# A change to a kernel

A Trainium2 kernel in Tile for eight cores. Each change is traced through the code before it is run; then its result is given, and at the end why.

## The inputs

From the reference program:

~~~python
kernel_name = 'mk_xattn_ffn_d1_seqx_r2_6a3d5d'
~~~

The reference program's inputs, by name, type and shape, before any split over the cores:

~~~text
x: bfloat16 [2, 2048, 512]
ctx_1024: bfloat16 [2, 128, 512]
L0_xattn_Wq: bfloat16 [512, 512]
L0_xattn_Wk: bfloat16 [512, 512]
L0_xattn_Wv: bfloat16 [512, 512]
L0_xattn_Wo: bfloat16 [512, 512]
L0_xattn_gq: bfloat16 [32]
L0_xattn_bq: bfloat16 [32]
L0_xattn_gk: bfloat16 [32]
L0_xattn_bk: bfloat16 [32]
L0_ffn_Win: bfloat16 [512, 64]
L0_ffn_bin_: bfloat16 [64]
L0_ffn_W1: bfloat16 [64, 16]
L0_ffn_b1: bfloat16 [64, 16]
L0_ffn_W2: bfloat16 [64, 16]
L0_ffn_b2: bfloat16 [64]
L0_ffn_Wout: bfloat16 [64, 512]
L0_ffn_bout: bfloat16 [512]
~~~

## The kernel

This version passes the check below.

~~~python
import concourse.bass as bass
import concourse.tile as tile
from concourse import mybir
from concourse.libnrt import PhysicalAddress
from concourse.replica_groups import get_dma_mask_from_physical, logical_to_physical_core_id
BF = mybir.dt.bfloat16
F32 = mybir.dt.float32
ACT = mybir.ActivationFunctionType
ALU = mybir.AluOpType
AX = mybir.AxisListType
ENG = mybir.EngineType
D = 512
H = 16
HD = 32
KV = 128
M = 64
NT = 4
EPS = 1e-5
SCALE = 1.0 / float(HD) ** 0.5
BOUND = 30.0
ORDER = (
    "n10 cT consts na0 n11 cTe rl0 rx0 k ke na1 rl1 kc n30 ksq xT0 rx1 n12 n31 kv na2 n13 xT1 xTe0 gp kln kex "
    "xTe1 kn na3 kb q0 rl2 qh0 rx2 gpp fpp qe0 g4 nm2 n32 fpe gc q1 tm fpw gb vv tme fl vve qe1 c0 cs sq0 cse "
    "c1 xT2 sq1 v0 ln0 xTe2 ex0 kt kte v1 q2 cb vb qn0 ln1 ec qe2 n33 xT3 s0b s0a flp xTe3 sd ex1 e0b wt c2 "
    "sa0 flx q3 sq2 v2 wte qn1 sae0 vx av0b e0a qe3 r0b s1b s1a o0b ww sa2 ln2 av0a sa1 wwe sae2 sa3 c3 r0a "
    "e1b wwb sae1 av1b ex2 sae3 qn2 o0a sq3 wi0 e1a oT0 v3 r1b o1b ln3 ex3 oTe0 wi1 fpc s2b s2a e2a av1a sg0 "
    "qn3 r1a sc0 o1a e2b wo0 oT1 av2a fpool s3b s3a bn0 ba0 rsl0 oTe1 r2a x2e0 av2b rsx0 r2b sb0 wo1 sg1 o2a "
    "e3a st0 o2b bn1 oT2 e3b ste0 sc1 av3b h0 wi2 ba1 r3b oTe2 av3a wo2 hh0 x2e1 rsl1 r3a rsx1 g0 sb1 o3b o3a "
    "st1 oT3 gT0 fi0a f0a ste1 bn2 oTe3 ba2 fi0b h1 f0b y0a y0b rsl2 wi3 sg2 hh1 sc2 rsx2 wo3 sb2 x2e2 g1 st2 "
    "bn3 ste2 gT1 ba3 fi1a f1a rsl3 fi1b f1b h2 sg3 y1a y1b rsx3 sc3 fi2a sb3 st3 hh2 x2e3 ste3 g2 gT2 fi2b h3 "
    "fi3b f2a y2a f2b hh3 fi3a y2b g3 gT3 f3a f3b y3a y3b"
).split()
GROUPS = {"near": (1, 2, 3), "far": (4, 5, 6, 7)}
PIECES = [n for n in ORDER if n[0] == "y"]
ON_ACT = frozenset((
    "cTe ke xTe0 xTe1 qe0 qe1 ste0 oTe2 x2e1 sb1 gT0 ste1 oTe3 y0a y0b x2e2 gT1 y1a y1b sb3 ste3 gT2 y2a y2b "
    "gT3 y3b"
).split())
ON_POOL = frozenset((
    "n32 n33 qn1 qn2 qn3"
).split())
ON_F32 = frozenset((
    "xTe2 xTe3 oTe0"
).split())
HALVED = ""
POST = "oT oTe wi wo bn x2e ba rsl rsx sg sc sb st ste h hh g gT fi f y".split()
HEAT = {"": 9, "cT": 5, "k": 4}
def swapped(r):
    return (r & 1) | ((r & 2) << 1) | ((r & 4) >> 1)
def input_shard_spec():
    return {
        "x": ("core_b", ("core_a", "hbm"), None),
        "ctx_1024": ("core_b", None, None),
        "L0_xattn_Wk": (None, ("core_a", "hbm")),
        "L0_xattn_Wv": (None, ("core_a", "hbm")),
    }
def kernel(tc, ins, outs):
    nc = tc.nc
    out = outs[0]
    x = ins["x"]
    ctx = ins["ctx_1024"]
    xt_view = x[:, :, :].rearrange("b (p t) d -> p (b t) d", t=NT)
    out_view = out[:, :, :].rearrange("b (r p t) d -> p (b r) t d", t=NT, p=128)
    from contextlib import ExitStack
    with ExitStack() as es:
        const = es.enter_context(tc.tile_pool(name="const", bufs=1))
        work = es.enter_context(tc.tile_pool(name="work", bufs=NT))
        ps_s = es.enter_context(tc.tile_pool(name="ps_s", bufs=2, space=bass.MemoryType.PSUM))
        ps = es.enter_context(tc.tile_pool(name="ps", bufs=4, space=bass.MemoryType.PSUM))
        recvs = [const.tile([128, 8, NT, D], BF, name=f"recv{i}") for i in range(2)]
        ysends = [const.tile([128, NT, D], BF, name=f"ysend{i}") for i in range(2)]
        knall = const.tile([128, 8, 128], BF, name="knall")
        vall = const.tile([128, 8, 128], BF, name="vall")
        wwall = const.tile([128, 8, M], BF, name="wwall")
        cc = es.enter_context(tc.collective(replica_groups=[list(range(8))],
                                         shared_outs=[r[:] for r in recvs] + [knall[:], vall[:], wwall[:]],
                                         sems=2 * len(PIECES) + 4))
        nc.scalar.preload_act_table_set("natural_log_exp_and_others")
        x_sb = const.tile([128, NT, D], BF, name="x_sb")
        c_sb = const.tile([128, D], BF, name="c_sb")
        wk = const.tile([128, 4, 128], BF, name="wk")
        wq = const.tile([128, 4, D], BF, name="wq")
        wv = const.tile([128, 4, 128], BF, name="wv")
        wo = const.tile([128, 4, D], BF, name="wo")
        win = const.tile([128, 4, M], BF, name="win")
        wout = const.tile([M + 1, D], BF, name="wout")
        gv = const.tile([HD, 3], BF, name="gv")
        fp = const.tile([M, 50], BF, name="fp")
        def wview(n):
            return ins[n][:, :].rearrange("(k p) n -> p k n", p=128)
        nc.sync.dma_start(c_sb[:], ctx[0, :, :])
        nc.sync.dma_start(x_sb[:, 0], xt_view[:, 0])
        nc.sync.dma_start(wk[:], ins["L0_xattn_Wk"][:, :].rearrange("(p k) n -> p k n", k=4))
        nc.sync.dma_start(x_sb[:, 1], xt_view[:, 1])
        nc.sync.dma_start(x_sb[:, 2], xt_view[:, 2])
        for h in range(2):
            nc.sync.dma_start(wq[:, :, h * 256:(h + 1) * 256], wview("L0_xattn_Wq")[:, :, h * 256:(h + 1) * 256])
        nc.sync.dma_start(x_sb[:, 3], xt_view[:, 3])
        for i, n in enumerate(("gq", "gk", "bq")):
            nc.sync.dma_start(gv[:, i:i + 1], ins["L0_xattn_" + n][:].unsqueeze(1))
        nc.sync.dma_start(wv[:], ins["L0_xattn_Wv"][:, :].rearrange("(p k) n -> p k n", k=4))
        ident = const.tile([128, 128], BF, name="ident")
        blk = const.tile([128, 4, HD], BF, name="blk")
        dup = const.tile([M, 2, M], BF, name="dup")
        eye2 = const.tile([128, M], BF, name="eye2")
        mean = const.tile([128, 128], BF, name="mean")
        epst = const.tile([128, 1], F32, name="epst")
        gT4 = const.tile([M + 1, NT, 128], BF, name="gT4")
        zeros = const.tile([128, 128], BF, name="zeros")
        nc.vector.memset(zeros[:], 0.0)
        nc.vector.memset(epst[:], EPS)
        nc.vector.memset(blk[:], 1.0 / HD)
        nc.vector.memset(mean[:], 1.0 / D)
        nc.vector.memset(gT4[M:M + 1, :, :], 1.0)
        with tc.manual_schedule(engines={ENG.Pool}):
            nc.gpsimd.memset(ident[:], 1.0)
            nc.gpsimd.affine_select(out=ident[:], in_=ident[:], pattern=[[-1, 128]], compare_op=ALU.is_equal,
                                    fill=0.0, base=0, channel_multiplier=1)
            nc.gpsimd.affine_select(out=blk[:], in_=blk[:], pattern=[[-HD, 4], [0, HD]], compare_op=ALU.is_ge,
                                    fill=0.0, base=0, channel_multiplier=1)
            nc.gpsimd.affine_select(out=blk[:], in_=blk[:], pattern=[[HD, 4], [0, HD]], compare_op=ALU.is_ge,
                                    fill=0.0, base=HD - 1, channel_multiplier=-1)
            nc.gpsimd.dma_start(fp[:, 0:16], ins["L0_ffn_W1"][:, :])
            nc.gpsimd.dma_start(fp[:, 16:32], ins["L0_ffn_b1"][:, :])
            nc.gpsimd.dma_start(fp[:, 32:48], ins["L0_ffn_W2"][:, :])
            nc.gpsimd.dma_start(fp[:, 48:49], ins["L0_ffn_bin_"][:].unsqueeze(1))
            nc.gpsimd.dma_start(fp[:, 49:50], ins["L0_ffn_b2"][:].unsqueeze(1))
            nc.gpsimd.tensor_copy(dup[:], ident[0:M, 0:M].unsqueeze(1).to_broadcast([M, 2, M]))
            nc.gpsimd.tensor_tensor(eye2[:], ident[:, 0:M], ident[:, M:2 * M], ALU.add)
        blk2 = blk[:].rearrange("p a b -> p (a b)")
        cen = const.tile([128, 128], BF, name="cen")
        one = const.tile([HD, 1], BF, name="one")
        nc.vector.memset(one[:], 1.0)
        warm = ps_s.tile([128, 2, 4, 128], F32, name="warm", tag="s")
        def heat(n):
            for _ in range(n):
                nc.tensor.matmul(warm[:, 0, 0, :], zeros[:], zeros[:],
                                 start=True, stop=True)
        rep = const.tile([HD, 4, HD], BF, name="rep")
        gp = const.tile([HD, 2], BF, name="gp")
        gsq = const.tile([HD, 2], F32, name="gsq")
        gfl = const.tile([HD, 2], BF, name="gfl")
        flag = const.tile([1, 1], mybir.dt.int32, name="flag")
        g4 = const.tile([128, 2], F32, name="g4")
        gc = const.tile([128, 128], BF, name="gc")
        tmat = const.tile([128, 128], BF, name="tmat")
        gbsel = const.tile([128, 4], BF, name="gbsel")
        cT = const.tile([128, 4, 128], BF, name="cT")
        kT = const.tile([128, 128], BF, name="kT")
        kn = const.tile([128, 128], BF, name="kn")
        vloc = const.tile([128, 128], BF, name="vloc")
        kt = const.tile([128, 4, 128], BF, name="kt")
        ec = const.tile([128, H], F32, name="ec")
        vx = const.tile([128, H, HD + 1], BF, name="vx")
        pf = const.tile([128, 25], F32, name="pf")
        bb = const.tile([128, 8], F32, name="bb")
        w1e = const.tile([128, 8, 128], BF, name="w1e")
        nb1e = const.tile([128, 8, 128], BF, name="nb1e")
        w2sel = const.tile([128, 8, 128], BF, name="w2sel")
        nc.vector.memset(w2sel[:], 0.0)
        wb = const.tile([M, 16], F32, name="wb")
        gcon = const.tile([M, 1], F32, name="gcon")
        winc = const.tile([128, 4, M], BF, name="winc")
        mv1 = const.tile([128, NT, 2], F32, name="mv1")
        rs1 = const.tile([128, NT, 1], F32, name="rs1")
        nm1 = const.tile([128, NT, 1], F32, name="nm1")
        sd1 = const.tile([128, NT, 1], F32, name="sd1")
        wchT = const.tile([128, 4, 128], BF, name="wchT")
        wwl = const.tile([128, M], BF, name="wwl")
        out_set = [0]
        P = {}
        S = {}
        def psum(n, shape, dt=F32):
            P[n] = ps.tile(shape, dt, name="p_" + n, tag="m")
            return P[n]
        def sbuf(n, t, shape, dt=BF):
            S[n + t] = work.tile(shape, dt, name=n)
            return S[n + t]
        def evac(n, dst, src):
            if n in ON_ACT:
                nc.scalar.copy(dst, src)
            else:
                nc.vector.tensor_copy(dst, src)
        def transposes(n, en, src, ks):
            mm = en in ON_ACT or en in ON_F32
            p = psum(n, [128, len(ks), 128], F32 if mm else BF)
            for z, k in enumerate(ks):
                blk_k = src[:, k, :] if n == "cT" else src[:, k * 128:(k + 1) * 128]
                if mm:
                    nc.tensor.matmul(p[:, z, :], blk_k, ident[:], start=True, stop=True)
                else:
                    nc.tensor.transpose(p[:, z, :], blk_k, ident[:])
        def proj_T(n, w, rhsT, dts):
            if n not in P:
                psum(n, [128, 4, 128])
            for dt in dts:
                for k in range(4):
                    nc.tensor.matmul(P[n][:, dt, :], w[:, k, dt * 128:(dt + 1) * 128], rhsT[:, k, :],
                                     start=(k == 0), stop=(k == 3))
        def rsqrt_eps(dst, tmp, var):
            nc.scalar.activation(tmp, var, ACT.Ln, bias=epst[0:var.shape[0], 0:1])
            nc.scalar.activation(dst, tmp, ACT.Exp, scale=-0.5)
        def consts():
            nc.vector.tensor_tensor(cen[:], ident[:], blk2, ALU.subtract)
            nc.vector.tensor_copy(rep[:], ident[0:HD, 0:HD].unsqueeze(1).to_broadcast([HD, 4, HD]))
        def gp_():
            nc.vector.tensor_tensor(gp[:, 0:1], gv[:, 0:1], gv[:, 1:2], ALU.mult)
            nc.vector.tensor_tensor(gp[:, 1:2], gv[:, 2:3], gv[:, 1:2], ALU.mult)
        def fl():
            nc.gpsimd.tensor_tensor(gsq[:], gp[:], gp[:], ALU.mult)
            nc.gpsimd.tensor_scalar(gfl[:], gsq[:], BOUND * BOUND / HD, None, ALU.is_gt)
        def flp():
            p = psum("flp", [1, 1])
            for z in range(2):
                nc.tensor.matmul(p[:], one[:], gfl[:, z:z + 1], start=(z == 0), stop=(z == 1))
        def flx():
            nc.vector.tensor_copy(flag[:], P["flp"][:])
        def gpp():
            nc.tensor.matmul(psum("gpp", [128, 2])[:], rep[:].rearrange("p a b -> p (a b)"), gp[:],
                             start=True, stop=True)
        def g4_():
            nc.vector.tensor_copy(g4[:], P["gpp"][:])
        def gc_():
            nc.vector.tensor_scalar(gc[:], cen[:], g4[:, 0:1], None, ALU.mult)
        def gb_():
            nc.vector.tensor_scalar(gbsel[:], blk[:, :, 0], g4[:, 1:2], float(HD), ALU.mult, ALU.mult)
        def tm():
            nc.tensor.matmul(psum("tm", [128, 128])[:], cen[:], gc[:], start=True, stop=True)
        def tme():
            nc.vector.tensor_copy(tmat[:], P["tm"][:])
        def cT_():
            transposes("cT", "cTe", c_sb[:].rearrange("s (p k) -> s k p", k=4), range(4))
        def cTe():
            evac("cTe", cT[:], P["cT"][:])
        def k_():
            p = psum("k", [128, 128])
            for k in range(4):
                nc.tensor.matmul(p[:], wk[:, k, :], cT[:, k, :], start=(k == 0), stop=(k == 3))
        def ke():
            evac("ke", kT[:], P["k"][:])
        def kc():
            nc.tensor.matmul(psum("kc", [128, 128])[:], cen[:], kT[:], start=True, stop=True)
        def ksq():
            nc.scalar.activation(sbuf("sq", "k", [128, 128])[:], P["kc"][:], ACT.Square)
        def kv():
            nc.tensor.matmul(psum("kv", [128, 128])[:], blk2, S["sqk"][:], start=True, stop=True)
        def kln():
            nc.scalar.activation(sbuf("lnv", "k", [128, 128], F32)[:], P["kv"][:], ACT.Ln, bias=epst[:, 0:1])
        def kex():
            nc.scalar.activation(sbuf("rr", "k", [128, 128])[:], S["lnvk"][:], ACT.Exp, scale=-0.5)
        def kn_():
            nc.vector.tensor_tensor(kn[:], P["kc"][:], S["rrk"][:], ALU.mult)
        def share(dst, src, sem):
            inc = cc.remote_dma_broadcast_einops(dst[:], src[:], remote_sem=sem, repeat="R p f -> S p R f")
            cc.wait_inc(sem, inc, acquire=[dst[:]])
        def kb():
            share(knall, kn, cc.sems[2 * len(PIECES) + 1])
            nc.gpsimd.memset(wo[0:1, 0, 0:1], 0.0)
            nc.sync.dma_start(wo[:], wview("L0_xattn_Wo"))
            nc.sync.dma_start(win[:], wview("L0_ffn_Win"))
            nc.sync.dma_start(wout[0:M, :], ins["L0_ffn_Wout"][:, :])
            nc.sync.dma_start(wout[M:M + 1, :], ins["L0_ffn_bout"][:].unsqueeze(0))
        def vb():
            share(vall, vloc, cc.sems[2 * len(PIECES) + 2])
        def kt_():
            nc.tensor.matmul(psum("kt", [128, 2, 2, 128])[:], tmat[:],
                             knall[:].rearrange("p (a r) k -> p a r k", a=2)[:, :, bass.ds(b_pe * 2, 2), :],
                             start=True, stop=True)
        def kte():
            evac("kte", kt[:].rearrange("p (a r) k -> p a r k", a=2), P["kt"][:])
        def cb():
            p = psum("cb", [128, H])
            for dt in range(4):
                nc.tensor.matmul(p[:, dt * 4:dt * 4 + 4], knall[:, bass.ds(b_pe * 2 + dt // 2 * 4 + dt % 2, 1), :].squeeze(1), gbsel[:],
                                 start=True, stop=True)
        def ec_():
            nc.scalar.activation(ec[:], P["cb"][:], ACT.Exp, scale=SCALE)
        def vv():
            p = psum("vv", [128, 128])
            for k in range(4):
                nc.tensor.matmul(p[:], cT[:, k, :], wv[:, k, :], start=(k == 0), stop=(k == 3))
        def vve():
            evac("vve", vloc[:], P["vv"][:])
        def vbatch():
            v_ = vall[:].rearrange("p (a r) (h d) -> p a (r h) d", a=2, d=HD)[:, :, bass.ds(b_dve * 8, 8), :]
            return vx[:].rearrange("p (a j) d -> p a j d", a=2)[:, :, :, 0:HD], v_
        def vx_():
            dst, v_ = vbatch()
            nc.vector.tensor_tensor(dst, v_, ec[:].rearrange("p (a j) -> p a j", a=2).unsqueeze(3).to_broadcast([128, 2, 8, HD]),
                                    ALU.mult)
            nc.vector.tensor_copy(vx[:, :, HD:HD + 1], ec[:].unsqueeze(2))
        def fpp():
            nc.tensor.matmul(psum("fpp", [128, 50])[:], dup[:].rearrange("p a b -> p (a b)"), fp[:],
                             start=True, stop=True)
        def fpe():
            p = P["fpp"]
            nc.vector.tensor_copy(pf[:, 24:25], p[:, 48:49])
            for jj in range(2):
                sl = slice(jj * M, (jj + 1) * M)
                nc.vector.tensor_copy(pf[sl, 0:24].rearrange("p (i j) -> p i j", i=3),
                                      p[sl, 0:48].rearrange("p (i j) -> p i j", i=3)[:, :, jj * 8:jj * 8 + 8])
        def fpw():
            nc.vector.scalar_tensor_tensor(bb[:], pf[:, 0:8], pf[:, 24:25], pf[:, 8:16], ALU.mult, ALU.add)
        def fpc():
            nc.vector.scalar_tensor_tensor(wb[:], fp[:, 0:16], pf[0:M, 24:25], fp[:, 16:32], ALU.mult, ALU.add)
            nc.vector.tensor_tensor(wb[:], wb[:], fp[:, 32:48], ALU.mult)
            nc.vector.tensor_reduce(gcon[:], wb[:], AX.X, ALU.add)
            nc.vector.tensor_tensor(gcon[:], gcon[:], fp[:, 49:50], ALU.add)
        def fpool():
            nc.gpsimd.tensor_copy(w1e[:], pf[:, 0:8].unsqueeze(2).to_broadcast([128, 8, 128]))
            nc.gpsimd.tensor_scalar(nb1e[:], bb[:].unsqueeze(2).to_broadcast([128, 8, 128]), -1.0, 0.0,
                                    ALU.mult, ALU.add)
            nc.gpsimd.tensor_tensor(w2sel[:, :, 0:M], eye2[:].unsqueeze(1).to_broadcast([128, 8, M]),
                                    pf[:, 16:24].unsqueeze(2).to_broadcast([128, 8, M]), ALU.mult)
        def cs_():
            p = psum("cs", [128, M])
            for k in range(4):
                nc.tensor.matmul(p[:], mean[:], win[:, k, :], start=(k == 0), stop=(k == 3))
        def cse():
            nc.vector.tensor_tensor(winc[:], win[:], P["cs"][:].unsqueeze(1).to_broadcast([128, 4, M]), ALU.subtract)
        def wt():
            transposes("wt", "wte", wo[:, bass.ds(pid_pe % 4, 1), :].squeeze(1), range(4))
        def wte():
            evac("wte", wchT[:], P["wt"][:])
        def ww():
            p = psum("ww", [128, M])
            for k in range(4):
                nc.tensor.matmul(p[:], wchT[:, k, :], winc[:, k, :], start=(k == 0), stop=(k == 3))
        def wwe():
            evac("wwe", wwl[:], P["ww"][:])
        def wwb():
            share(wwall, wwl, cc.sems[2 * len(PIECES) + 3])
        def sd():
            nc.gpsimd.tensor_scalar(sd1[:], mv1[:, :, 1:2], EPS, 0.0, ALU.add, ALU.add)
            nc.gpsimd.tensor_tensor(sd1[:], sd1[:], rs1[:], ALU.mult)
        def n1(t, i):
            nc.vector.bn_stats(sbuf("l1st", t, [128, 6], F32)[:], x_sb[:, i, :])
        def na(t, i):
            nc.vector.bn_aggr(mv1[:, i, :], S["l1st" + t][:])
        def rl(t, i):
            j = slice(i, NT if i == 2 else i + 1)
            nc.scalar.activation(rs1[:, j, :], mv1[:, j, 1:2], ACT.Ln, bias=epst[:, 0:1])
        def rx(t, i):
            j = slice(i, NT if i == 2 else i + 1)
            nc.scalar.activation(rs1[:, j, :], rs1[:, j, :], ACT.Exp, scale=-0.5)
        def nm(t, i):
            nc.gpsimd.tensor_tensor(nm1[:, 2:NT, :], mv1[:, 2:NT, 0:1], rs1[:, 2:NT, :], ALU.mult)
            nc.gpsimd.tensor_scalar(nm1[:, 2:NT, :], nm1[:, 2:NT, :], -1.0, 0.0, ALU.mult, ALU.add)
        def n3(t, i):
            xh = sbuf("xh", t, [128, D])
            if "n3" + t in ON_POOL:
                nc.gpsimd.tensor_scalar(xh[:], x_sb[:, i, :], rs1[:, i, :], nm1[:, i, :], ALU.mult, ALU.add)
            else:
                nc.vector.tensor_scalar(xh[:], x_sb[:, i, :], mv1[:, i, 0:1], rs1[:, i, :], ALU.subtract, ALU.mult)
        def xT(t, i):
            transposes("xT" + t, "xTe" + t, S["xh" + t], range(4))
        def xTe(t, i):
            evac("xTe" + t, sbuf("xT", t, [128, 4, 128])[:], P["xT" + t][:])
        def q(t, i):
            proj_T("q" + t, wq, S["xT" + t], range(2 if t == "0" else 4))
        def qh(t, i):
            proj_T("q" + t, wq, S["xT" + t], range(2, 4))
        def qe(t, i):
            evac("qe" + t, sbuf("qT", t, [128, 4, 128])[:], P["q" + t][:])
        def c(t, i):
            nc.tensor.matmul(psum("c" + t, [128, 4, 128])[:], cen[:], S["qT" + t][:], start=True, stop=True)
        def sq(t, i):
            nc.scalar.activation(sbuf("sq", t, [128, 4, 128])[:], P["c" + t][:], ACT.Square)
        def v(t, i):
            nc.tensor.matmul(psum("v" + t, [128, 4, 128])[:], blk2, S["sq" + t][:], start=True, stop=True)
        def ln(t, i):
            nc.scalar.activation(sbuf("lnv", t, [128, 4, 128], F32)[:], P["v" + t][:], ACT.Ln, bias=epst[:, 0:1])
        def ex(t, i):
            nc.scalar.activation(sbuf("rr", t, [128, 4, 128])[:], S["lnv" + t][:], ACT.Exp, scale=-0.5)
        def qn(t, i):
            e_ = nc.gpsimd if "qn" + t in ON_POOL else nc.vector
            e_.tensor_tensor(sbuf("qn", t, [128, 4, 128])[:], S["qT" + t][:], S["rr" + t][:], ALU.mult)
        def s(t, i, h):
            if h == "b":
                return
            ps4 = [ps_s.tile([128, 2, 4, 128], F32, name="p_s", tag="s") for _ in "ab"]
            P["s" + t + "a"], P["s" + t + "b"] = ps4
            for dt in range(4):
                for r in range(4):
                    nc.tensor.matmul(ps4[r // 2][:, r % 2, dt, :], kt[r * HD:(r + 1) * HD, dt, :],
                                     S["qn" + t][r * HD:(r + 1) * HD, dt, :], start=True, stop=True)
        def e(t, i, h):
            nc.scalar.activation(sbuf("pr" + h, t, [128, 2, 4, 128])[:], P["s" + t + h][:], ACT.Exp, scale=SCALE)
        def av(t, i, h):
            p = psum("av" + t + h, [128, 2, 4, HD + 1])
            for rr in range(2):
                r = "ab".index(h) * 2 + rr
                for dt in range(4):
                    nc.tensor.matmul(p[:, rr, dt, :], S["pr" + h + t][:, rr, dt, :], vx[:, dt * 4 + r, :],
                                     start=True, stop=True)
        def r(t, i, h):
            nc.vector.reciprocal(sbuf("rd" + h, t, [128, 2, 4, 1], F32)[:], P["av" + t + h][:, :, :, HD:HD + 1])
        def o(t, i, h):
            if "o" + t not in S:
                sbuf("o", t, [128, H, HD])
            ov = S["o" + t][:].rearrange("p (a r) d -> p r a d", r=4)
            r0 = "ab".index(h) * 2
            nc.vector.tensor_tensor(ov[:, r0:r0 + 2], P["av" + t + h][:, :, :, 0:HD],
                                    S["rd" + h + t][:].to_broadcast([128, 2, 4, HD]), ALU.mult)
        def half(h, n):
            return range(n) if h is None else range("ab".index(h) * n // 2, ("ab".index(h) + 1) * n // 2)
        def halved(t):
            return t in HALVED and not out_set[0]
        def cols(h):
            return slice(half(h, D)[0], half(h, D)[-1] + 1)
        def oT(t, i, h=None):
            n = t + (h or "")
            transposes("oT" + n, "oTe" + n, S["o" + t][:].rearrange("p h d -> p (h d)"), half(h, 4))
        def oTe(t, i, h=None):
            n = t + (h or "")
            evac("oTe" + n, sbuf("oT", n, [128, len(half(h, 4)), 128])[:], P["oT" + n][:])
        def wi(t, i, h=None):
            p = psum("wo" + t + (h or ""), [128, len(half(h, D))])
            nc.tensor.matmul(p[:], ident[:], x_sb[:, i, cols(h)], start=True, stop=False)
        def wo_(t, i, h=None):
            for k in range(4):
                oTk = S["oT" + t][:, k, :] if h is None else S["oT" + t + "ab"[k // 2]][:, k % 2, :]
                nc.tensor.matmul(P["wo" + t + (h or "")][:], oTk, wo[:, k, cols(h)], start=False, stop=(k == 3))
        def x2e(t, i, h=None):
            if "x2" + t not in S:
                sbuf("x2", t, [128, D])
            evac("x2e" + t + (h or ""), S["x2" + t][:, cols(h)], P["wo" + t + (h or "")][:])
        def bn(t, i, h=None):
            if "l2st" + t not in S:
                sbuf("l2st", t, [128, 2, 6], F32)
            nc.vector.bn_stats(S["l2st" + t][:, 1 if h == "b" else 0, :], P["wo" + t + (h or "")][:])
        def ba(t, i):
            st_ = S["l2st" + t][:, 0:2 if halved(t) else 1, :]
            nc.vector.bn_aggr(sbuf("mv", t, [128, 2], F32)[:], st_)
        def rsl(t, i):
            nc.scalar.activation(sbuf("rs", t, [128, 1], F32)[:], S["mv" + t][:, 1:2], ACT.Ln, bias=epst[:, 0:1])
        def rsx(t, i):
            nc.scalar.activation(S["rs" + t][:], S["rs" + t][:], ACT.Exp, scale=-0.5)
        def sa(t, i):
            p = psum("sa" + t, [128, M])
            for k in range(4):
                nc.tensor.matmul(p[:], S["xT" + t][:, k, :], winc[:, k, :], start=(k == 0), stop=(k == 3))
        def sae(t, i):
            nc.vector.tensor_scalar(sbuf("sae", t, [128, M], F32)[:], P["sa" + t][:], sd1[:, i, :], None, ALU.mult)
        def sg(t, i):
            p = psum("sg" + t, [128, M])
            for k in range(4):
                nc.tensor.matmul(p[:], S["oT" + t][:, k, :], wwall[:, k, :], start=(k == 0), stop=(k == 3))
        def sc(t, i):
            nc.vector.tensor_tensor(sbuf("sc", t, [128, M])[:], P["sg" + t][:], S["sae" + t][:], ALU.add)
        def sb(t, i):
            d = sbuf("sd", t, [128, 2, M])
            src = S["sc" + t][:].unsqueeze(1).to_broadcast([128, 2, M])
            if "sb" + t in ON_ACT:
                nc.scalar.activation(d[:], src, ACT.Copy, scale=S["rs" + t][:, 0:1])
            else:
                nc.vector.tensor_scalar(d[:], src, S["rs" + t][:, 0:1], None, ALU.mult)
        def st(t, i):
            nc.tensor.matmul(psum("st" + t, [128, 128])[:], S["sd" + t][:].rearrange("p a m -> p (a m)"),
                             ident[:], start=True, stop=True)
        def ste(t, i):
            evac("ste" + t, sbuf("sT", t, [128, 128])[:], P["st" + t][:])
        def h_(t, i, h=None):
            n = len(half(h, 8))
            j = slice(half(h, 8)[0], half(h, 8)[-1] + 1)
            nc.vector.tensor_tensor(sbuf("h", t + (h or ""), [128, n, 128])[:],
                                    S["sT" + t][:].unsqueeze(1).to_broadcast([128, n, 128]), w1e[:, j, :], ALU.mult)
        def hh(t, i, h=None):
            n = t + (h or "")
            j = slice(half(h, 8)[0], half(h, 8)[-1] + 1)
            nc.vector.tensor_tensor(S["h" + n][:], S["h" + n][:], nb1e[:, j, :], ALU.max)
        def g(t, i, h=None):
            if "g" + t not in P:
                psum("g" + t, [128, 128])
            for z, j in enumerate(half(h, 8)):
                nc.tensor.matmul(P["g" + t][:], w2sel[:, j, :], S["h" + t + (h or "")][:, z, :],
                                 start=(j == 0), stop=(j == 7))
        def gT_(t, i):
            if "gT" + t in ON_ACT:
                nc.scalar.activation(gT4[0:M, i, :], P["g" + t][0:M, :], ACT.Identity, bias=gcon[:, 0:1])
            else:
                nc.vector.tensor_scalar(gT4[0:M, i, :], P["g" + t][0:M, :], gcon[:, 0:1], None, ALU.add)
        def fi(t, i, h=None):
            p = psum("f" + t + (h or ""), [128, len(half(h, D))])
            nc.tensor.matmul(p[:], ident[:], S["x2" + t][:, cols(h)], start=True, stop=False)
        def f(t, i, h=None):
            nc.tensor.matmul(P["f" + t + (h or "")][:], gT4[:, i, :], wout[:, cols(h)], start=False, stop=True)
        def y(t, i, h=None):
            evac("y" + t + (h or ""), ysends[out_set[0]][:, i, cols(h)], P["f" + t + (h or "")][:])
        steps = dict(consts=consts, gp=gp_, fl=fl, flp=flp, flx=flx, gpp=gpp, g4=g4_, gc=gc_, gb=gb_, tm=tm, tme=tme, cT=cT_, cTe=cTe, k=k_,
                     ke=ke, kc=kc, ksq=ksq, kv=kv, kln=kln, kex=kex, kn=kn_, kb=kb, vb=vb, vve=vve, kt=kt_, kte=kte, cb=cb, ec=ec_, vv=vv,
                     vx=vx_, fpp=fpp, fpe=fpe, fpw=fpw, fpc=fpc, fpool=fpool, cs=cs_, cse=cse, wt=wt, wte=wte, ww=ww, wwe=wwe, wwb=wwb, sd=sd)
        tile_steps = dict(n1=n1, na=na, rl=rl, rx=rx, nm=nm, n3=n3, xT=xT, xTe=xTe, q=q, qh=qh, qe=qe, c=c, sq=sq, v=v, ln=ln,
                          ex=ex, qn=qn, s=s, e=e, av=av, r=r, o=o, oT=oT, oTe=oTe, wi=wi, wo=wo_, x2e=x2e, bn=bn,
                          ba=ba, rsl=rsl, rsx=rsx, sa=sa, sae=sae, sc=sc, sg=sg, sb=sb, st=st, ste=ste, h=h_, hh=hh, g=g,
                          gT=gT_, fi=fi, f=f, y=y)
        with tc.manual_schedule(engines={ENG.PE, ENG.Activation, ENG.DVE, ENG.Pool}):
            pid_pe = nc.tensor.partition_id()
            b_pe = (pid_pe // 2) % 2
            b_dve = (nc.vector.partition_id() // 2) % 2
            heat(HEAT[""])
            for name in ORDER:
                if name in steps:
                    steps[name]()
                elif name[-1] in "ab":
                    tile_steps[name[:-2]](name[-2], int(name[-2]), name[-1])
                else:
                    tile_steps[name[:-1]](name[-1], int(name[-1]))
                heat(HEAT.get(name, 0))
        def exchange(z0, pieces):
            recv, ysend = recvs[z0], ysends[z0]
            for arm in tc.SwitchCoreId([ENG.Pool, ENG.SP], n=256):
                lr = arm.logical % 8
                blk_ = swapped(lr)
                base = (arm.logical - lr) % 128
                def phys(rank):
                    return logical_to_physical_core_id(base + rank, arm.pa.node_id)
                def mask(rank):
                    return get_dma_mask_from_physical(phys(rank), phys(0))
                if lr == 0 and z0 == 0:
                    cc.wait_entry_barrier(synchronizes=[])
                def incs(g):
                    return sum(bin(mask(swapped(o))).count("1") for o in GROUPS[g])
                def send(t, h, sem):
                    pa = PhysicalAddress.from_phys(phys(0), node_id=arm.pa.node_id)
                    cc.remote_dma(recv[:, blk_, t, cols(h)], ysend[:, t, cols(h)], remote_sem=cc.sems[sem],
                                  pid=pa.pnc, routing_id=pa.rid, dma_engine_mask=mask(lr))
                if z0:
                    sem = 2 * len(PIECES)
                    if lr != 0:
                        send(slice(0, NT), None, sem)
                        continue
                    cc.wait_inc(cc.sems[sem], sum(incs(g) for g in GROUPS), acquire=[recv[:, 1:8]])
                    nc.sync.dma_start(out_view[:, 0], ysend[:])
                    nc.sync.dma_start(out_view[:, 1:8].rearrange("p r t d -> p r (t d)"),
                                      recv[:, 1:8].rearrange("p r t d -> p r (t d)"))
                    continue
                j = 0
                for t, parts in pieces:
                    if lr == 0:
                        nc.sync.dma_start(out_view[:, 0, t], ysend[:, t])
                        for k, (h, g) in enumerate((h, g) for h in parts for g in GROUPS):
                            rows = slice(GROUPS[g][0], GROUPS[g][-1] + 1)
                            cc.wait_inc(cc.sems[j + k], incs(g), acquire=[recv[:, rows, t, cols(h)]])
                            nc.sync.dma_start(out_view[:, rows, t, cols(h)], recv[:, rows, t, cols(h)])
                    else:
                        for k, h in enumerate(parts):
                            send(t, h, j + 2 * k + (blk_ in GROUPS["far"]))
                    j += 2 * len(parts)
        parts_of = {}
        for n in PIECES:
            parts_of.setdefault(int(n[1]), []).append(n[2:] or None)
        exchange(0, list(parts_of.items()))
        unsafe = nc.values_load(flag[0:1, 0:1], min_val=0, max_val=2 * HD)
        with tc.If(unsafe > 0):
            out_set[0] = 1
            gbB = const.tile([128, 128], BF, name="gbB")
            nc.vector.tensor_copy(gbB[:], g4[:, 1:2].to_broadcast([128, 128]))
            kng = const.tile([128, 4, 128], BF, name="kng")
            nc.vector.tensor_copy(kng[:].rearrange("p (a r) k -> p a r k", a=2),
                                  knall[:].rearrange("p (a r) k -> p a r k", a=2)[:, :, bass.ds(b_dve * 2, 2), :])
            nc.vector.tensor_copy(*vbatch())
            for i in range(NT):
                t = str(i)
                sbuf("o", t, [128, H, HD])
                ov = S["o" + t][:].rearrange("p (a r) d -> p r a d", r=4)
                for r_ in range(4):
                    sm = psum("sm", [128, 4, 128])
                    rows = slice(r_ * HD, (r_ + 1) * HD)
                    for dt in range(4):
                        nc.tensor.matmul(sm[:, dt, :], S["qn" + t][rows, dt, :], kt[rows, dt, :], start=True, stop=False)
                        nc.tensor.matmul(sm[:, dt, :], gbB[rows, :], kng[rows, dt, :], start=False, stop=True)
                    mx = work.tile([128, 4, 1], F32, name="mx")
                    nc.vector.tensor_reduce(mx[:, :, 0], sm[:], AX.X, ALU.max)
                    sd_ = work.tile([128, 4, 128], F32, name="sd_")
                    nc.vector.tensor_tensor(sd_[:], sm[:], mx[:].to_broadcast([128, 4, 128]), ALU.subtract)
                    pm = work.tile([128, 4, 128], BF, name="pm")
                    nc.scalar.activation(pm[:], sd_[:], ACT.Exp, scale=SCALE)
                    den = work.tile([128, 4, 1], F32, name="den")
                    nc.vector.tensor_reduce(den[:, :, 0], pm[:], AX.X, ALU.add)
                    nc.vector.reciprocal(den[:], den[:])
                    pt = psum("pt", [128, 4, 128], BF)
                    for dt in range(4):
                        nc.tensor.transpose(pt[:, dt, :], pm[:, dt, :], ident[:])
                    pT = work.tile([128, 4, 128], BF, name="pT")
                    nc.vector.tensor_copy(pT[:], pt[:])
                    av_ = psum("avm", [128, 4, HD])
                    for dt in range(4):
                        nc.tensor.matmul(av_[:, dt, :], pT[:, dt, :], vx[:, dt * 4 + r_, 0:HD], start=True, stop=True)
                    nc.vector.tensor_tensor(ov[:, r_], av_[:], den[:].to_broadcast([128, 4, HD]), ALU.mult)
                for key in ("x2", "l2st"):
                    S.pop(key + t)
                P.pop("g" + t)
                for name in POST:
                    tile_steps[name](t, i)
            exchange(1, [])
~~~

## The check

Each version is built for the chip and then run in the instruction-level simulator with its race detector on. The run must end, and the outputs must be finite and agree with the reference within bounds. A version can fail by a data race, a semaphore race, a deadlock, NaN or inf, wrong values, a read of memory that it has not written, or a refusal by the build. The simulator fills memory that was never written with NaN and refuses most reads of bytes that still belong to an earlier tile. Tile gives a tile its slot at its first write; tiles of one tag take their slots in the order in which the code first writes them, while other ready work may be reordered; a deadlock over slots is found when the kernel is built. The race detector takes semaphore waits and drains, with what follows from them, as order. Queue order serves between TensorE's matmuls and transposes, except in the row-tile case below; on another engine it does not order a compute instruction's write after an earlier compute instruction's read, whatever the distance. It also counts as data races, when nothing orders them, two engines on one PSUM bank and 32-partition quadrant, reads included; two matmuls from different row tiles of one tiling mode into one bank and quadrant; and two Pool instructions in which different Q7 cores both read or both write the same 16 partitions, the cores being counted from each operand's start partition. A wait on an engine's compute instruction covers its earlier compute instructions. Most reads of SBUF or PSUM bytes last written under another tensor's name are refused, padding included.

## Change 1, to the kernel above

~~~diff
--- before.py
+++ after.py
@@ -19,28 +19,27 @@
 SCALE = 1.0 / float(HD) ** 0.5
 BOUND = 30.0
 ORDER = (
-    "n10 cT consts na0 n11 cTe rl0 rx0 k ke na1 rl1 kc n30 ksq xT0 rx1 n12 n31 kv na2 n13 xT1 xTe0 gp kln kex "
-    "xTe1 kn na3 kb q0 rl2 qh0 rx2 gpp fpp qe0 g4 nm2 n32 fpe gc q1 tm fpw gb vv tme fl vve qe1 c0 cs sq0 cse "
-    "c1 xT2 sq1 v0 ln0 xTe2 ex0 kt kte v1 q2 cb vb qn0 ln1 ec qe2 n33 xT3 s0b s0a flp xTe3 sd ex1 e0b wt c2 "
-    "sa0 flx q3 sq2 v2 wte qn1 sae0 vx av0b e0a qe3 r0b s1b s1a o0b ww sa2 ln2 av0a sa1 wwe sae2 sa3 c3 r0a "
-    "e1b wwb sae1 av1b ex2 sae3 qn2 o0a sq3 wi0 e1a oT0 v3 r1b o1b ln3 ex3 oTe0 wi1 fpc s2b s2a e2a av1a sg0 "
-    "qn3 r1a sc0 o1a e2b wo0 oT1 av2a fpool s3b s3a bn0 ba0 rsl0 oTe1 r2a x2e0 av2b rsx0 r2b sb0 wo1 sg1 o2a "
-    "e3a st0 o2b bn1 oT2 e3b ste0 sc1 av3b h0 wi2 ba1 r3b oTe2 av3a wo2 hh0 x2e1 rsl1 r3a rsx1 g0 sb1 o3b o3a "
-    "st1 oT3 gT0 fi0a f0a ste1 bn2 oTe3 ba2 fi0b h1 f0b y0a y0b rsl2 wi3 sg2 hh1 sc2 rsx2 wo3 sb2 x2e2 g1 st2 "
-    "bn3 ste2 gT1 ba3 fi1a f1a rsl3 fi1b f1b h2 sg3 y1a y1b rsx3 sc3 fi2a sb3 st3 hh2 x2e3 ste3 g2 gT2 fi2b h3 "
-    "fi3b f2a y2a f2b hh3 fi3a y2b g3 gT3 f3a f3b y3a y3b"
+    "cT n10 cTe k na0 n11 rl0 na1 rx0 n30 ke xT0 consts rl1 rx1 kc ksq n31 xTe0 n12 xT1 n13 xTe1 gp q0 kv na2 "
+    "kln kex qh0 na3 q1 rl2 qe0 gpp rx2 qe1 fl kn g4 cs c0 vv sq0 nm2 c1 sq1 cse gc tm gb vve tme kb n32 v0 "
+    "xT2 kt ln0 v1 cb ex0 xTe2 kte q2 ec flp ln1 n33 qn0 s0b s0a xT3 ex1 fpp vb qe2 e0b c2 sd flx xTe3 fpe wt "
+    "qn1 wte q3 sq2 fpw v2 ww e0a ln2 vx s1b s1a e1a qe3 wwe av0a ex2 r0a sa1 sa0 wwb fpool sae1 sae0 av0b r0b "
+    "o0a sa2 av1a sae2 o0b qn2 r1a c3 e1b wi0 oT0 s2b s2a o1a sq3 av1b oTe0 v3 fpc r1b wo0 o1b e2b av2b ln3 "
+    "e2a r2b oT1 o2b oTe1 ex3 wi1 av2a sg0 bn0 wo1 r2a ba0 rsl0 rsx0 x2e0 sc0 o2a oT2 sb0 qn3 st0 bn1 sg1 ste0 "
+    "s3b oTe2 sc1 ba1 s3a sa3 h0 rsl1 x2e1 rsx1 wi2 e3b sg2 e3a sae3 wo2 sc2 sb1 hh0 st1 av3b g0 bn2 r3b ste1 "
+    "av3a ba2 rsl2 gT0 o3b rsx2 x2e2 fi0a f0a y0a h1 r3a sb2 o3a fi0b f0b st2 y0b ste2 hh1 fi1a oT3 oTe3 wi3 "
+    "g1 h2 wo3 hh2 gT1 f1a bn3 fi1b f1b y1a g2 ba3 y1b sg3 gT2 rsl3 fi2a sc3 f2a fi2b f2b rsx3 x2e3 y2b sb3 "
+    "st3 fi3a y2a ste3 h3 fi3b hh3 g3 gT3 f3a f3b y3b y3a"
 ).split()
 GROUPS = {"near": (1, 2, 3), "far": (4, 5, 6, 7)}
 PIECES = [n for n in ORDER if n[0] == "y"]
 ON_ACT = frozenset((
-    "cTe ke xTe0 xTe1 qe0 qe1 ste0 oTe2 x2e1 sb1 gT0 ste1 oTe3 y0a y0b x2e2 gT1 y1a y1b sb3 ste3 gT2 y2a y2b "
-    "gT3 y3b"
+    "cTe ke xTe1 qe1 oTe1 x2e0 ste0 oTe2 x2e1 ste1 gT0 x2e2 y0a y0b ste2 oTe3 gT1 y1a y1b sb3 y2a ste3 gT3 y3b"
 ).split())
 ON_POOL = frozenset((
-    "n32 n33 qn1 qn2 qn3"
+    "n32 n33 qn1 qn3"
 ).split())
 ON_F32 = frozenset((
-    "xTe2 xTe3 oTe0"
+    "-"
 ).split())
 HALVED = ""
 POST = "oT oTe wi wo bn x2e ba rsl rsx sg sc sb st ste h hh g gT fi f y".split()
@@ -92,13 +91,13 @@
         nc.sync.dma_start(x_sb[:, 0], xt_view[:, 0])
         nc.sync.dma_start(wk[:], ins["L0_xattn_Wk"][:, :].rearrange("(p k) n -> p k n", k=4))
         nc.sync.dma_start(x_sb[:, 1], xt_view[:, 1])
-        nc.sync.dma_start(x_sb[:, 2], xt_view[:, 2])
         for h in range(2):
             nc.sync.dma_start(wq[:, :, h * 256:(h + 1) * 256], wview("L0_xattn_Wq")[:, :, h * 256:(h + 1) * 256])
+        nc.sync.dma_start(x_sb[:, 2], xt_view[:, 2])
+        nc.sync.dma_start(wv[:], ins["L0_xattn_Wv"][:, :].rearrange("(p k) n -> p k n", k=4))
         nc.sync.dma_start(x_sb[:, 3], xt_view[:, 3])
         for i, n in enumerate(("gq", "gk", "bq")):
             nc.sync.dma_start(gv[:, i:i + 1], ins["L0_xattn_" + n][:].unsqueeze(1))
-        nc.sync.dma_start(wv[:], ins["L0_xattn_Wv"][:, :].rearrange("(p k) n -> p k n", k=4))
         ident = const.tile([128, 128], BF, name="ident")
         blk = const.tile([128, 4, HD], BF, name="blk")
         dup = const.tile([M, 2, M], BF, name="dup")
~~~

### Trace

1. The diff, hunk by hunk.
 - Hunk 1, `ORDER`: the trace order of all steps on PE, Activation, DVE and Pool changes. It touches tags `"m"` (4 one-bank slots) and `"s"` (2 two-bank slots), and moves steps that read loaded weights (`cs`, `cse`, `wt`, `wo`) and `kb`, which carries loads.
 - `ON_ACT`: `xTe0` and `qe0` go to DVE; `oTe1`, `x2e0` and `ste2` go to Activation, among others.
 - `ON_POOL`: `qn2` goes to DVE.
 - `ON_F32`: becomes `"-"`, which matches no step.
 - Hunk 2: the `x_sb[:, 2]` load moves after the two `wq` loads, and `wv` moves before `x_sb[:, 3]`.

2. DMA moves. Does a moved load fall after a reader in trace order? All of these loads are traced before `manual_schedule` opens. Readers `n12`, `n13`, `q0` and `vv` come later, so Tile records write then read on `x_sb`, `wq` and `wv`. No shape changes. Nothing is disturbed here.

3. `ON_F32` and `ON_ACT`. `transposes` uses `mm = en in ON_ACT or en in ON_F32`. For `xTe0`, `xTe2` and `xTe3`, `mm` is now False, so `psum(n, [128, 4, 128], BF)` is 1024 bytes, within one bank, and `nc.tensor.transpose` writes bf16 to a bf16 tile. The PSUM page of the Trainium skill says a transpose writes the input dtype uncast, and the runs of 128 are even and aligned. `oTe1` in `ON_ACT` makes the F32 form, 2048 bytes, exactly one bank. `qn2` on DVE reads two SBUF tensors, both starting at partition 0. All legal.

4. `consts` moves behind `xT0`. First readers of `cen` are `kc`, then `gc`; of `rep`, `gpp`. The order reads `xT0 consts rl1 rx1 kc`, so both are written first. `ident` and `blk` come from Pool before the block. The new order is sound for these.

5. Slots of tag `"m"`, early part. First writes: cT, k, xT0, kc fill four slots. xT1 needs one: `cTe` precedes it. q0 takes the slot that `ke` frees; kv the one `xTe0` frees; q1 the one `xTe1` frees. `kc` stays live until `kn`. gpp comes after `qe0`, and kv was read by `kln`; cs finds another free slot after `qe1`, `kn` and `g4`. No reader needed for a slot stands behind the blocked PE write in a cycle.

6. Slots, middle. flp is live until `flx`; xT3 until `xTe3`; fpp until `fpe`; c2 until `sq2`. At c2 the live set is flp, xT3, fpp, c2, which is four, since `qe2` precedes `c2`. wt needs a fifth; `flx` and `xTe3` both stand before it and depend on nothing later on PE. For tag `"s"`: s1 follows `e0b` and `e0a`; s2 follows `e1a` and `e1b`; s3 follows `e2b` and `e2a`. No slot deadlock is found in these places.

7. The moved reads of weights. Where is each written? `wk`, `wq` and `wv` are loaded at the top. `wo`, `win` and `wout` are not: their loads sit inside `kb`:
 `nc.sync.dma_start(wo[:], wview("L0_xattn_Wo"))`
 `nc.sync.dma_start(win[:], wview("L0_ffn_Win"))`
 So every reader of these three must follow `kb` in `ORDER`.
 - Before: `kn na3 kb q0 ... c0 cs sq0 cse`; `kb` first, then `cs`.
 - After: `fl kn g4 cs c0 vv sq0 nm2 c1 sq1 cse gc tm gb vve tme kb n32 v0`. Here `cs` and `cse` come before `kb`.

8. What `cs` does in this version. `cs_` issues for k = 0..3
 `nc.tensor.matmul(p[:], mean[:], win[:, k, :], start=(k == 0), stop=(k == 3))`.
 k = 0 reads `win[:, 0, :]`, k = 1 `win[:, 1, :]`, and k = 3 `win[:, 3, :]`; 128 partitions by 64 bf16 each. Is there another writer of `win` earlier? The other mentions are the allocation `win = const.tile([128, 4, M], BF, name="win")`, the reads in `cs_` and `cse`, and the load in `kb`. The memsets before the block cover `zeros`, `epst`, `blk`, `mean`, `gT4`, `one` and `w2sel`, not `win`. So no write precedes the read.

9. Could the load nevertheless land first? Tile takes dependencies from the access history as the code is traced. The load traced after the reads is a write after a read, so it must wait for `cs` and `cse`. PE is under `manual_schedule`, so `cs` keeps its place. Also a tile gets its slot at its first write, so at `cs` the tile has none. Every schedule reads bytes this kernel has not written under that name.

10. Consequence if the read were let through. Unwritten bytes are NaN; `p` in `cs`, then `winc` from `nc.vector.tensor_tensor(winc[:], win[:], P["cs"]...)`, then `sa`, `ww` and `wwall` would all be NaN. But the read itself of unwritten memory comes first, at the matmul of `cs`.

11. Other readers of `kb` loads: `wt` reads `wo` in line 3 of the new order, after `kb`; `wo0` and `f0a` read `wo` and `wout` later still. These close. `vb` follows `vve`, `wwb` follows `wwe`, `vx` follows `vb` and `ec`, and `kt` and `cb` follow `kb` for `knall`.

12. Sending order: `y2b y2a` and `y3b y3a` give `parts_of` entries in that order, and sender and receiver index the same `j` from the same list, eight pieces in all. Consistent.

13. Weighing. The read of `win` before its only write is certain on every schedule and precedes any output. A refusal by the builder over a tile without a slot is possible, as is NaN as the reported symptom, but the direct forecast is a read of never-written memory.

Verdict before the run: it reads memory that it has not written, or goes out of bounds (chance of passing: 3 in 100).

### Result

The version read memory that it had not written, or went out of bounds.

~~~text
concourse.bass_interp.WorkerFailure: Worker process crashed during simulation: 1 (exit code 1), 2 (exit code 1), 3 (exit code 1), 4 (exit code 1), 5 (exit code 1), 6 (exit code 1), 7 (exit code 1), 8 (exit code 1)
Worker 1 raised RuntimeError: Attempt to read data for sbuf tensor win_123 (id: 19) accessed memory that's uninitialized
(The other workers' errors are in this exception's `raised`, and on stderr.)
~~~

## Trying a fix

Steps 7 to 9 found this fault. The message's sbuf tensor `win_123` is `win`, read by `cs_` before the load in `kb`; all 8 workers crashed. A repair can trace `kb` after `kn` and before `cs`. Moving only `kb` does this and leaves the PE order and PSUM allocations alone.

~~~diff
--- before.py
+++ after.py
@@ -21,5 +21,5 @@
 ORDER = (
     "cT n10 cTe k na0 n11 rl0 na1 rx0 n30 ke xT0 consts rl1 rx1 kc ksq n31 xTe0 n12 xT1 n13 xTe1 gp q0 kv na2 "
-    "kln kex qh0 na3 q1 rl2 qe0 gpp rx2 qe1 fl kn g4 cs c0 vv sq0 nm2 c1 sq1 cse gc tm gb vve tme kb n32 v0 "
+    "kln kex qh0 na3 q1 rl2 qe0 gpp rx2 qe1 fl kn kb g4 cs c0 vv sq0 nm2 c1 sq1 cse gc tm gb vve tme n32 v0 "
     "xT2 kt ln0 v1 cb ex0 xTe2 kte q2 ec flp ln1 n33 qn0 s0b s0a xT3 ex1 fpp vb qe2 e0b c2 sd flx xTe3 fpe wt "
     "qn1 wte q3 sq2 fpw v2 ww e0a ln2 vx s1b s1a e1a qe3 wwe av0a ex2 r0a sa1 sa0 wwb fpool sae1 sae0 av0b r0b "
~~~

`kb` now follows its producer `kn` and precedes `cs` and `cse`, so both wait for the `win` load, as in the passing kernel. The broadcast waits on no later PE step, and `kb` takes no PSUM slot. Recounting tag "m" through `ORDER` gives at most four live tiles. A race or numeric fault elsewhere in the changed order, hidden by the early crash, remains the small risk. Chance of passing: 88 in 100.

The patched version passed the check.

The pass confirms that `kb` traced between `kn` and `cs` cures the fault. It was not run on a chip. The rest of the change stays; only the late place of `kb` is given up, so Pool now issues the broadcast before `nm2`. Moving `cs` and `cse` behind `kb`, or the `win` load to the top-level loads, are other places to mend. No hunk was tested alone.

## Why change 1 failed

Deciding rule: Tile takes dependencies from the access history in traced order, so a read traced before the only write gets no wait. The order comes from the code, the refusal from the message. It is likely the matmul of `cs` that was refused, since `cse` also needs its result.

The original kernel was protected by `kn na3 kb` before `cs`.

A chip would be harmed (not run): `cs` and `cse` would use whatever SBUF held, spoiling `winc` and with it `sa` and `ww`.

The trace in hindsight. Steps 7, 8 and the dependency argument of step 9 decided it.

Step 4 is false in "First readers of `cen` are `kc`, then `gc`": after `kc` come `c0` and `c1`, then `gc`; the conclusion holds, as `consts` precedes all.

Step 8's memset list omits `ident`, which Pool also fills earlier; `win` is still absent.

Step 9's "so at `cs` the tile has none" brought no refusal by the build: the build succeeded and the simulator read `win_123` as memory, uninitialized rather than unplaced.

The conclusions of steps 5 and 6 that no slot deadlock arises are borne out by the pass of the patched version, whose PE order is the same. The result settles step 13's doubts: neither a build refusal nor NaN came first. The patched version showed no second fault.

To carry over. When a step order is rewritten, list every write made inside a step, loads such as those in `kb` included, and check that each read that needs the written bytes is traced after it.
